# A change to a kernel

A Trainium2 kernel in raw Bass. Each change is traced through the code before it is run; then its result is given, and at the end why.

## The inputs

The reference program's inputs, by name, type and shape:

~~~text
x: float32 [2, 64, 96, 96]
L0_conv_n1_g: float32 [64]
L0_conv_n1_b: float32 [64]
L0_conv_w3: float32 [64, 1, 3, 3]
L0_conv_b3: float32 [64]
L0_conv_w5: float32 [64, 1, 5, 5]
L0_conv_b5: float32 [64]
L0_conv_w7: float32 [64, 1, 7, 7]
L0_conv_b7: float32 [64]
L0_conv_gate_w: float32 [64, 64]
L0_conv_gate_b: float32 [64]
L0_conv_proj_w: float32 [64, 64]
L0_conv_proj_b: float32 [64]
L0_conv_n2_g: float32 [64]
L0_conv_n2_b: float32 [64]
L0_conv_q_w: float32 [64, 64]
L0_conv_q_b: float32 [64]
L0_conv_k_w: float32 [64, 64]
L0_conv_k_b: float32 [64]
L0_conv_v_w: float32 [64, 64]
L0_conv_v_b: float32 [64]
~~~

## The kernel

This version passes the check below. Parts that the changes do not touch are left out, as marked.

~~~python
from contextlib import ExitStack
import numpy as np
import concourse.bass as bass
from concourse import mybir
F32 = mybir.dt.float32
F16 = mybir.dt.float16
ALU = mybir.AluOpType
ACT = mybir.ActivationFunctionType
AX = mybir.AxisListType
RMAX = bass.bass_isa.ReduceOp.max
B, C, H, W = 2, 64, 96, 96
P = 128
N = H * W
HR = H // 2
NHALF = HR * W
EPS = 1e-5
CH = 512
HCH = CH // 2
NCH = NHALF // CH
NBLK = N // CH
NPAIR = N // (2 * P)
NQT = CH // P
NVIS = NQT * NCH
GP = 4
NG = NPAIR // GP
NSLOT = 12
H_ACT, H_DVE = 2, 3
KW = 7
PAD = KW // 2
WINDOWS, GRP = 4, 32
WROWS = H // WINDOWS
WIN = WROWS + 2 * PAD
BIAS_ROW = WIN
XW = W + 2 * PAD
GROUPS, COLS = 4, 4
NK = C // GROUPS
NSET = NK // COLS
WN = WINDOWS * W
TAP_COLS = NK * KW
BAND_ROWS = 4
BAND_GROUPS = WROWS // BAND_ROWS
K_ROWS = KW + 1
AHEAD = 4
ROW_SUMS = 12
LASTS = NBLK - 1
DUMP_AFTER = (8, 9, 11, 12, 14, 15, 17, 18, 20, 21, 23, 25, 27, 29, 31, 33, 35, 35)
NDUMP = len(DUMP_AFTER)
DUMPS_SUMMED = 6
RECS = 8
SEEDED = (0, 1)
QK_TOP = 2.0 ** 14
ROUNDING = 1.0 + 2.0 ** -10
ONE = 2.0 ** 14
M_ROW = 1.0 / (ONE * 64)
def program(nc, x, x_rows, conv_w, per_row, per_channel, matrices, matrices_t, out):
    with ExitStack() as ctx:
        def sb(name, shape, dt=F32):
            return ctx.enter_context(nc.sbuf_tensor(name, shape, dt))
        def sem(name):
            return ctx.enter_context(nc.semaphore(name))
        def flat(t):
            return t.rearrange("p a b -> p (a b)")
        f_dram = nc.dram_tensor("f_scratch", (B, C, N), F32, kind="Internal").ap()
# ... lines 64 to 70 left out
        core = sb("core", [P, P])
        edges = sb("edges", [P, 4])
        wT = sb("wT", [P, 5, P])
        WG, WP, WV, WQ, WK = range(5)
# ... lines 75 to 79 left out
        N_XR, N_BANDS = B * NK * WINDOWS * XW, TAP_COLS * WROWS
        N_E, N_Q = NSLOT * 2 * CH, NHALF
# ... lines 82 to 84 left out
        E = arena[:, 0:N_E].rearrange("p (t s c) -> p t s c", s=NSLOT, t=2)
        QQ = arena[:, N_E:N_E + N_Q].bitcast(F16).rearrange("p (h n) -> p h n", h=2)
        KK = arena[:, N_E + N_Q:N_E + 2 * N_Q].bitcast(F16).rearrange("p (h n) -> p h n", h=2)
# ... lines 88 to 90 left out
        N_QS = 2 * 3 * CH // 2
        QS = arena2[:, 0:N_QS].bitcast(F16).rearrange("p (s k c) -> p s k c", s=2, k=3)
        accA = arena2[:, N_QS:N_QS + 2 * CH].rearrange("p (s c) -> p s c", s=2)
        accB = arena2[:, N_QS + 2 * CH:N_QS + 3 * CH]
        N_SHIFT, N_W = WROWS * GRP, GROUPS * TAP_COLS
# ... lines 96 to 113 left out
        QM = sb("QM", [P, 2, CH], F16)
        mseed = sb("mseed", [P, 2, CH])
        mxp = sb("mxp", [P, NQT, NCH])
        m4 = sb("m4", [P, NQT])
        negm = sb("negm", [P, NQT, P], F16)
        accS = sb("accS", [P, CH])
        accD = sb("accD", [P, 2, 2 * CH])
        pva = sb("pva", [P, HCH])
        pvb = sb("pvb", [P, HCH])
        pvt = sb("pvt", [P, HCH])
        rsum = sb("rsum", [P, HCH])
        rec = sb("rec", [P, HCH])
        xst = sb("xst", [P, 2, HCH])
        ot = sb("ot", [P, 2, HCH])
        V = vals[:].rearrange("p (t h c) -> p t h c", h=2, c=C)
        T = E[:, 0, 0:4, :]
        gs = E[:, 1, 0:4, :]
        QH, QL, KH, KL = QQ[:, 0, :], QQ[:, 1, :], KK[:, 0, :], KK[:, 1, :]
        ps = ctx.enter_context(nc.psum_tensor("ps", [P, 8, CH], F32))
        S_BANK, MX_BANK, ACC_BANK, SUM_BANK = 0, 4, 6, 7
        GS_PAIRS = 4
        STAT_BANK = 3
        STAT1_BANK = (7, 3)
        PROJ_BANK = 2
        prm_in = sem("prm_in")
        mat_in = sem("mat_in")
# ... lines 140 to 197 left out
        pv_free = sem("pv_free")
        adda_free = sem("adda_free")
        addb_free = sem("addb_free")
        accb_out = sem("accb_out")
        dumped = [sem("dumped0"), sem("dumped1")]
        sum_ready = sem("sum_ready")
        rs_ready = sem("rs_ready")
        rs_copied = sem("rs_copied")
        rec_ready = sem("rec_ready")
        pv_summed = sem("pv_summed")
        acc_free = sem("acc_free")
        xst_ready = [sem("xst_ready0"), sem("xst_ready1")]
        o_ready = sem("o_ready")
        o_stored = [sem("o_stored0"), sem("o_stored1")]
        QK_CHUNKS = [(0, 0)] + [(1, c) for c in range(NCH)] + [(0, c) for c in range(1, NCH)]
        ITEMS = QK_CHUNKS + [(2, g) for g in range(NCH)]
        LOOK = 3
        LATE = 2
        ITEM_BANK = (2, 3, 6)
        FIRST_MX = (0, 4)
        def looks_after(i):
            each = len(ITEMS) - LOOK - LATE
            return range(min(max(0, i - LOOK), each) * NVIS // each, min(max(0, i + 1 - LOOK), each) * NVIS // each)
        BESIDE = 2 * NSET - 2
        def conv_bank(s):
            return 4 if s >= BESIDE else 4 * (s % 2)
        def blk(b, j):
            return NBLK * b + j
        def slot_of(par, p):
            return (NPAIR * par + p) % NSLOT
        def is_seeded(b, p):
            return b in SEEDED and p % 2 == 1 and p >= 3
        SEEDS = sum(is_seeded(SEEDED[0], p) for p in range(NPAIR))
        def seeds_before(b, j, p):
            return SEEDS * (NBLK * SEEDED.index(b) + j) + sum(is_seeded(b, q) for q in range(p))
        def pair0(b, j):
            return NPAIR * blk(b, j)
        def dumps_before(b, j, g):
            return 16 * (NDUMP // 2 * (LASTS * b + j) + g // 2)
# ... lines 237 to 239 left out
            def load_x(b):
                for h in (0, 1):
                    sp.dma_start(xs[C * h:C * h + C, :], x[b, :, h * NHALF:(h + 1) * NHALF]).then_inc(x_ready, 16)
            def load_rows(b):
                for q in range(NSET):
                    at = slice(COLS * q, COLS * q + COLS)
                    sp.dma_start(xr[:, b, at, :, :], x_rows[b, :, at, :, :]).then_inc(xr_in[b][q], 16)
            def put_convolved(b, q):
                s = NSET * b + q
                sp.wait_ge(conv_out, s + 1)
                for h in range(COLS):
                    sp.dma_start(f_dram[b].rearrange("(h g q) (r n) -> q h r g n", h=COLS, g=GROUPS, r=WROWS)[q, h],
                                 evac[GRP * h:GRP * h + WROWS, s % 2, :, :]).then_inc(f_out[s % 2], 16)
            def written(s):
                sp.wait_ge(f_out[s % 2], 16 * COLS * (s // 2 + 1))
            def get_convolved(b, q):
                for half in (0, 1):
                    sp.dma_start(f[C * half + q:C * half + C:NSET, :], f_dram[b, q:C:NSET, half * NHALF:(half + 1) * NHALF]
                                 ).then_inc(f_in, 16)
# ... lines 259 to 282 left out
            def stage_queries(at, half):
                for part, of in ((0, QH), (1, QL)):
                    for h in (0, 1):
                        sp.dma_start(QS[C * h:C * h + C, half, part, :], of[C * half:C * half + C, bass.ds(at, CH)]
                                     ).then_inc(qs_in[half], 16)
            def stage_max_queries(at, half):
                for h in (0, 1):
                    sp.dma_start(QM[C * h:C * h + C, half, :], QH[C * half:C * half + C, bass.ds(at, CH)]
                                 ).then_inc(qm_in[half], 16)
            def first_queries(b):
                sp.wait_ge(hi_ready, 2 * NCH * b + 1)
                stage_max_queries(0, 0)
                stage_max_queries(0, 1)
                written(BESIDE)
                written(BESIDE + 1)
                sp.wait_ge(lo_ready, 2 * NCH * b + 1)
                stage_queries(0, 0)
            def pixels(at, half, h):
                return bass.ds(at + half * NHALF + h * HCH, HCH)
            def attend(b, i, par, store, queries=True, max_queries=True):
                n = blk(b, 2 * i + par)
                here, after, before = i * CH, (i + 1) * CH, (i - 1) * CH
                if not isinstance(i, int):
                    here, after, before = sp.snap(here), sp.snap(after), sp.snap(before)
                if queries:
                    if not (b == 0 and par == 0 and isinstance(i, int) and i == 0):
                        sp.wait_ge(s_ready, NPAIR * n)
                    stage_queries(after if par else here, 1 - par)
                if max_queries:
                    sp.wait_ge(mx_ready, NVIS * (n + 1))
                    stage_max_queries(after, par)
                if not (b == 0 and isinstance(i, int) and i == 0):
                    sp.wait_ge(o_ready, n)
                for h in (1, 0):
                    sp.dma_start(xst[C * h:C * h + C, par, :], x1[C * par:C * par + C, bass.ds(here + h * HCH, HCH)]
                                 ).then_inc(xst_ready[par], 16)
                if store:
                    store_out(b, i - 1, before, par)
            def store_out(b, i, at, par):
                sp.wait_ge(o_ready, blk(b, 2 * i + par) + 2)
                for h in (0, 1):
                    sp.dma_start(out[b, :, pixels(at, par, h)], ot[C * h:C * h + C, par, :]
                                 ).then_inc(o_stored[par], 16)
# ... lines 326 to 349 left out
        def _(pool):
# ... lines 351 to 357 left out
            nc.gpsimd.affine_select(out=band, in_=band, compare_op=ALU.not_equal, fill=1.0, base=0,
                                    pattern=[[-1, WROWS], [1, GRP]], channel_multiplier=-1).then_inc(pool_step, 1)
            pool.wait_ge(pool_step, 3)
            nc.gpsimd.affine_select(out=band, in_=band, compare_op=ALU.is_ge, fill=0.0, base=KW - 1,
                                    pattern=[[0, WROWS], [0, GRP]], channel_multiplier=-1).then_inc(pool_step, 1)
            pool.wait_ge(pool_step, 4)
            last = shifts[0:K_ROWS, :, BIAS_ROW]
            nc.gpsimd.affine_select(out=last, in_=last, compare_op=ALU.not_equal, fill=1.0, base=-KW,
                                    pattern=[[0, WROWS]], channel_multiplier=1).then_inc(shifts_ready, 1)
            pool.wait_ge(shifts_ready, 1)
            nc.gpsimd.affine_select(out=ident[:], in_=ident[:], compare_op=ALU.not_equal, fill=1.0, base=0,
                                    pattern=[[-1, P]], channel_multiplier=1).then_inc(const_ready, 1)
            nc.gpsimd.memset(one16[:], ONE).then_inc(const_ready, 1)
            nc.gpsimd.sem_inc(adda_free, NSLOT)
            pool.wait_ge(wstat_ready, 1)
            nc.gpsimd.partition_all_reduce(wmax[:], wstat[:], P, RMAX).then_inc(wmax_ready, 1)
            pool.wait_ge(core_ready, 1)
            for k in range(NSET):
                for e, w in enumerate((0, WINDOWS - 1)):
                    pool.wait_ge(rows_scaled, NK + COLS * (k + 1))
                    at = xr[:, 1, COLS * k:COLS * k + COLS, w, PAD:PAD + W]
                    nc.gpsimd.tensor_tensor(at, at, edges[:, e:e + 1].unsqueeze(2).to_broadcast([P, COLS, W]), ALU.mult
                                            ).then_inc(xr_ready, 1)
            def add_a(n, p):
                e = E[:, 0, slot_of(n % 2, p), :]
                pool.wait_ge(e_ready, NPAIR * n + p + 2)
                pool.wait_ge(adda_free, NSLOT + NPAIR * n + p)
                nc.gpsimd.tensor_tensor(accA[:, n % 2, :], accA[:, n % 2, :], e, ALU.add).then_inc(adda_free, 1)
            def first_a(n):
                pool.wait_ge(e_ready, NPAIR * n + 3)
                nc.gpsimd.tensor_tensor(accA[:, n % 2, :], E[:, 0, slot_of(n % 2, 0), :], E[:, 0, slot_of(n % 2, 1), :],
                                        ALU.add).then_inc(adda_free, 2)
            def dump(b, j, g):
                n, k = blk(b, j), g % 2
                at = slot_of(n % 2, 2 * g)
                pool.wait_ge(e_ready, NPAIR * n + 2 * g + 3)
                if g >= 2:
                    pool.wait_ge(dumped[k], dumps_before(b, j, g))
                    pool.dma_start(accD[:, k, :], E[:, 1, at:at + 2, :].rearrange("p s c -> p (s c)"), accum_op=ALU.add
                                   ).then_inc(dumped[k], 16)
                else:
                    if n:
                        pool.wait_ge(accb_out, n)
                    pool.dma_start(accD[:, k, :], E[:, 1, at:at + 2, :].rearrange("p s c -> p (s c)")).then_inc(dumped[k], 16)
            def total(n):
                pool.wait_ge(adda_free, NSLOT + NPAIR * (n + 1))
                pool.wait_ge(accb_out, n + 1)
                if n:
                    pool.wait_ge(rs_ready, n)
                nc.gpsimd.tensor_tensor(accS[:], accA[:, n % 2, :], accB[:], ALU.add).then_inc(sum_ready, 1)
            def fill_source(n):
                pool.wait_ge(m_ready, n + 1)
                nc.gpsimd.tensor_scalar(mseed[:, n % 2, :], QS[:, n % 2, 2, :], ONE * C, None, ALU.mult).then_inc(mseed_ready, 1)
            def attend(b, j):
                n = blk(b, j)
                fill_source(n)
                first_a(n)
                for p in range(2, NPAIR):
                    add_a(n, p)
                    if j < LASTS:
                        for g in range(NDUMP):
                            if DUMP_AFTER[g] == p:
                                dump(b, j, g)
                    if j and p == DUMPS_SUMMED + 2:
                        total(n - 1)
                    if j and p == 12:
                        pool.wait_ge(acc_free, 4 * n)
                        if n > 1:
                            pool.wait_ge(o_ready, n)
                        nc.gpsimd.tensor_tensor(pvt[:], pva[:], pvb[:], ALU.add).then_inc(pv_summed, 1)
                    if j and p == 33:
                        pool.wait_ge(rec_ready, RECS * n)
                        pool.wait_ge(pv_summed, n)
                        nc.gpsimd.tensor_tensor(pvt[:], pvt[:], rec[:], ALU.mult).then_inc(norm_done, 1)
            for b in range(B):
                for c in range(NCH):
                    pool.wait_ge(sig_ready, NCH * b + c + 1)
                    at = f[:, c * CH:(c + 1) * CH]
                    nc.gpsimd.tensor_tensor(at, at, gs[:, c % 3, :], ALU.mult).then_inc(fg_ready, 1)
                pool.wait_ge(spread_ready, b + 1)
                nc.gpsimd.partition_all_reduce(reach[:], spread[:], P, RMAX).then_inc(reach_ready, 1)
                for c, (which, chunk) in enumerate(QK_CHUNKS):
                    n = 2 * NCH * b + c
                    cols = slice(chunk * CH, (chunk + 1) * CH)
                    hi, lo = ((QH, QL), (KH, KL))[which]
                    pool.wait_ge(t_ready, n + 1)
                    pool.wait_ge(hi_ready, n + 1)
                    nc.gpsimd.tensor_tensor(lo[:, cols], T[:, c % 4, :], hi[:, cols], ALU.subtract).then_inc(lo_ready, 1)
                for j in range(NBLK):
                    attend(b, j)
                n = blk(b, NBLK - 1)
                if b + 1 < B:
                    total(n)
                else:
                    pool.wait_ge(acc_free, 4 * (n + 1))
                    pool.wait_ge(o_ready, n + 1)
                    nc.gpsimd.tensor_tensor(pvt[:], pva[:], pvb[:], ALU.add).then_inc(pv_summed, 1)
        @block.scalar
        def _(act):
            act.sem_inc(e_ready, 1)
            def exponentials(n, p):
                m = NPAIR * n + p
                buf = p % 2
                act.wait_ge(s_ready, m + 1)
                act.wait_ge(pv_free, m + 1)
                act.wait_ge(adda_free, m + 1)
                if m >= NSLOT:
# ... lines 465 to 467 left out
                        act.wait_ge(dumped[q // 2 % 2], dumps_before(b, j, q // 2) + 16)
                    else:
                        act.wait_ge(addb_free, NPAIR * b + q + 1)
                nc.scalar.activation(E[:, :, slot_of(n % 2, p), :],
                                     ps[:, S_BANK + 2 * buf:S_BANK + 2 * buf + 2, :],
                                     ACT.Exp, scale=bnd[:, 6:7]).then_inc(e_ready, 1)
            def move_pv(n, parts=((0, 0), (0, 1), (1, 0), (1, 1))):
                act.wait_ge(pv_free, NSLOT + NPAIR * (n + 1))
                if n:
                    act.wait_ge(pv_summed, n)
                for k, h in parts:
                    nc.scalar.activation((pva, pvb)[k][C * h:C * h + C, :],
                                         ps[C * k:C * k + C, ACC_BANK, h * HCH:(h + 1) * HCH], ACT.Copy).then_inc(acc_free, 1)
            def copy_row_sums(n, bank):
                act.wait_ge(rs_ready, n + 1)
                if n:
                    act.wait_ge(rec_ready, RECS * n)
                nc.scalar.activation(rsum[:], ps[:, bank, 0:HCH], ACT.Copy).then_inc(rs_copied, 1)
            def widen_maxima(n):
                act.wait_ge(m4_done, n + 1)
                if n:
                    act.wait_ge(mb_ready, n)
                nc.scalar.activation(negm[:], m4[:].unsqueeze(2).to_broadcast([P, NQT, P]), ACT.Copy, scale=-M_ROW
                                     ).then_inc(nm_ready, 1)
            def place_maxima(n):
                act.wait_ge(mb_ready, n + 1)
                nc.scalar.activation(QS[:, n % 2, 2, :], ps[:, S_BANK, :], ACT.Copy).then_inc(m_ready, 1)
            def seed(b, j, p):
                n = blk(b, j)
                act.wait_ge(mseed_ready, n + 1)
                act.wait_ge(e_ready, NPAIR * n + p)
                nc.scalar.activation(ps[:, S_BANK + 2:S_BANK + 4, :], mseed[:, n % 2, :].unsqueeze(1).to_broadcast([P, 2, CH]), ACT.Copy
                                     ).then_inc(seeded, 1)
            def attend(b, j):
                n = blk(b, j)
                for p in range(NPAIR):
                    exponentials(n, p)
                    if p == ROW_SUMS + 3 and j:
                        copy_row_sums(n - 1, S_BANK)
                    if p + 2 < NPAIR and is_seeded(b, p + 2):
                        seed(b, j, p + 2)
                    if p == 1 and j:
                        move_pv(n - 1, ((0, 0), (0, 1)))
                        act.wait_ge(acc_free, 4 * n - 1)
                        move_pv(n - 1, ((1, 0),))
                    if p == NPAIR - 3 and j + 1 < NBLK:
                        widen_maxima(n + 1)
                    if p == NPAIR - 1 and j + 1 < NBLK:
                        place_maxima(n + 1)
            def root(n):
                act.wait_ge(var_ready, n + 1)
                nc.scalar.activation(var[:, 1:2], var[:, 0:1], ACT.Sqrt).then_inc(root_ready, 1)
            def scale_rows(b, k):
                at = xr[:, b, k, :, PAD:PAD + W]
                nc.scalar.activation(at, at, ACT.Identity, bias=aff1[:, b, 1, k:k + 1], scale=aff1[:, b, 0, k:k + 1]
                                     ).then_inc(rows_scaled, 1)
            def take_bands(i):
                act.wait_ge(bands_ps, i + 1)
                nc.scalar.activation(bands[:, :, BAND_ROWS * i:BAND_ROWS * i + BAND_ROWS].rearrange("p m r -> p r m"),
                                     ps[:, i, 0:BAND_ROWS * TAP_COLS].rearrange("p (r m) -> p r m", r=BAND_ROWS), ACT.Copy
                                     ).then_inc(bands_out, 1)
# ... lines 529 to 535 left out
            for b in range(B):
                if b:
                    act.wait_ge(adda_free, NSLOT + pair0(b, 0) - GS_PAIRS)
                    act.wait_ge(addb_free, NPAIR * b - GS_PAIRS)
                for c in range(NCH):
                    n = NCH * b + c
                    act.wait_ge(gate_ready, n + 1)
                    if c >= 3:
                        act.wait_ge(fg_ready, n - 2)
                    nc.scalar.activation(gs[:, c % 3, :], ps[:, c % 2, :], ACT.Sigmoid,
                                         bias=prm[:, GB:GB + 1]).then_inc(sig_ready, 1)
                    if b and c in (1, 2):
                        move_pv(blk(b, 0) - 1, ((c - 1, 0), (c - 1, 1)))
                    if b and c == 3:
                        copy_row_sums(blk(b, 0) - 1, MX_BANK + 1)
                if b == 0:
                    act.wait_ge(conv_ps, BESIDE + 1)
                    act.wait_ge(f_out[BESIDE % 2], 16 * COLS * (BESIDE // 2))
                    nc.scalar.activation(evac[:, BESIDE % 2, :, :], ps[:, 4:8, 0:WN], ACT.Copy).then_inc(conv_out, 1)
                act.wait_ge(x1_spread, b + 1)
                nc.scalar.activation(spread[:, 1:2], spread[:, 1:2], ACT.Sqrt).then_inc(spread_ready, 1)
# ... lines 557 to 562 left out
                for i, (which, chunk) in enumerate(ITEMS):
# ... lines 564 to 566 left out
                    if which == 2:
                        act.wait_ge(v_ps, NCH * b + chunk + 1)
                        nc.scalar.activation(vals[:, chunk * CH:(chunk + 1) * CH], ps[:, bank, :], ACT.Copy).then_inc(v_out, 1)
                    else:
                        n = 2 * NCH * b + i
# ... lines 572 to 578 left out
                                             bias=plus, scale=by).then_inc(t_ready, 1)
                place_maxima(blk(b, 0))
                for j in range(NBLK):
                    attend(b, j)
                if b + 1 == B:
                    move_pv(blk(b, NBLK - 1))
        @block.vector
        def _(dve):
            steps = [0]
            def chain(ins):
                steps[0] += 1
                ins.then_inc(dve_step, 1)
                dve.wait_ge(dve_step, steps[0])
            dve.sem_inc(o_ready, 1)
            dve.sem_inc(mx_free, 1)
            def row_masks():
                chain(nc.vector.tensor_reduce(fold[:], ident[:].rearrange("p (g i) -> p i g", g=GROUPS), AX.X, ALU.add))
                nc.vector.tensor_reduce(edges[:, 0:1], fold[:, 0:PAD], AX.X, ALU.add)
                nc.vector.tensor_reduce(edges[:, 1:2], fold[:, WROWS + PAD:WIN], AX.X, ALU.add)
                chain(nc.vector.tensor_reduce(edges[:, 2:3], fold[:, PAD:PAD + WROWS], AX.X, ALU.add))
                chain(nc.vector.tensor_scalar(edges[:, 0:2], edges[:, 0:2], -1.0, 1.0, ALU.mult, ALU.add))
                nc.vector.tensor_scalar(core[:], ones[:], edges[:, 2:3], None, ALU.mult).then_inc(core_ready, 1)
            def joint_kernel():
                dve.wait_ge(cw_in, 16)
                r = slice(0, K_ROWS)
                chain(nc.vector.tensor_tensor(wsum[r, :], wraw[r, 0, :], wraw[r, 1, :], ALU.add))
                nc.vector.tensor_tensor(wsum[r, :], wsum[r, :], wraw[r, 2, :], ALU.add).then_inc(wsum_ready, 1)
            def weight_norms():
                dve.wait_ge(nat_in, 32)
                dve.wait_ge(prm_in, 16)
                for k in (0, 1):
                    nc.vector.tensor_reduce(wstat[:, k:k + 1], wnat[:, k, :], AX.X, ALU.add,
                                            apply_absolute_value=True)
                    nc.vector.tensor_reduce(wstat[:, 2 + k:3 + k], prm[:, QB + k:QB + k + 1], AX.X, ALU.max,
                                            apply_absolute_value=True)
                    last = nc.vector.tensor_reduce(wstat[:, 4 + k:5 + k], prm[:, G2 + k:G2 + k + 1], AX.X, ALU.max,
                                                   apply_absolute_value=True)
                last.then_inc(wstat_ready, 1)
# ... lines 617 to 638 left out
            def norm(n, gamma, beta):
                moments(n, 1.0 / P, gamma)
                nc.vector.scalar_tensor_tensor(out=aff[:, 1:2], in0=aff[:, 0:1], scalar=tot[:, 0:1], in1=prm[:, beta:beta + 1],
                                               op0=ALU.mult, op1=ALU.add).then_inc(aff_ready, 1)
            def row_stats(b):
                for k in range(NK):
                    if k % COLS == 0:
                        dve.wait_ge(xr_in[b][k // COLS], 16)
                    nc.vector.bn_stats(bn1[:, k, :], xr[:, b, k, :, PAD:PAD + W]).then_inc(bn1_done, 1)
                dve.wait_ge(bn1_done, NK * (b + 1))
                nc.vector.bn_aggr(mv[:], flat(bn1[:])).then_inc(st_in, 1)
            def row_norm(b):
                dve.wait_ge(rowp_in, 16)
                moments(b, 1.0 / H)
                chain(nc.vector.tensor_scalar(aff1[:, b, 0, :], rowp[:, 0, :], tot[:, 1:2], None, ALU.mult))
                nc.vector.scalar_tensor_tensor(out=aff1[:, b, 1, :], in0=aff1[:, b, 0, :], scalar=tot[:, 0:1],
                                               in1=rowp[:, 1, :], op0=ALU.mult, op1=ALU.add).then_inc(aff_ready, 1)
            def mask_rows(k):
                dve.wait_ge(rows_scaled, COLS * (k + 1))
                for e, w in enumerate((0, WINDOWS - 1)):
                    at = xr[:, 0, COLS * k:COLS * k + COLS, w, PAD:PAD + W]
                    nc.vector.tensor_scalar(at, at, edges[:, e:e + 1], None, ALU.mult).then_inc(xr_ready, 1)
            def take_convolved(s):
                dve.wait_ge(conv_ps, s + 1)
                if s >= 2:
                    dve.wait_ge(f_out[s % 2], 16 * COLS * (s // 2))
                nc.vector.tensor_copy(evac[:, s % 2, :, :], ps[:, conv_bank(s):conv_bank(s) + 4, 0:WN]).then_inc(conv_out, 1)
            def reduce_max(m, v, bank=MX_BANK):
                if v == 0 and m:
                    dve.wait_ge(m4_done, m // NVIS)
                dve.wait_ge(mx_ready, m + 1)
                nc.vector.reduce_max(flat(mxp[:])[:, v:v + 1], flat(ps[:, bank:bank + 2, :]), AX.X).then_inc(mx_free, 1)
            def maxima(n):
                dve.wait_ge(mx_free, 1 + NVIS * (n + 1))
                if n:
                    dve.wait_ge(nm_ready, n)
                nc.vector.reduce_max(m4[:], mxp[:], AX.X).then_inc(m4_done, 1)
            def add_b(b, n, p):
                e = E[:, 1, slot_of(n % 2, p), :]
                dve.wait_ge(e_ready, NPAIR * n + p + 2)
                if p == 1:
                    nc.vector.tensor_tensor(ps[:, SUM_BANK, :], E[:, 1, slot_of(n % 2, 0), :], e, ALU.add).then_inc(addb_free, 2)
                else:
                    dve.wait_ge(addb_free, NPAIR * b + p)
                    nc.vector.tensor_tensor(ps[:, SUM_BANK, :], ps[:, SUM_BANK, :], e, ALU.add).then_inc(addb_free, 1)
            def sum_dumps(b, j):
                n = blk(b, j)
                for k in (0, 1):
                    dve.wait_ge(dumped[k], dumps_before(b, j + 1, 0))
                chain(nc.vector.tensor_tensor(accD[:, 0, :], accD[:, 0, :], accD[:, 1, :], ALU.add))
                if n:
                    dve.wait_ge(sum_ready, n)
                nc.vector.tensor_tensor(accB[:], accD[:, 0, 0:CH], accD[:, 0, CH:2 * CH], ALU.add).then_inc(accb_out, 1)
            def sums_out(b, n):
                dve.wait_ge(addb_free, NPAIR * (b + 1))
                if n:
                    dve.wait_ge(sum_ready, n)
                nc.vector.tensor_copy(accB[:], ps[:, SUM_BANK, :]).then_inc(accb_out, 1)
                dve.wait_ge(accb_out, n + 1)
            def reciprocals(n, k):
                dve.wait_ge(rs_copied, n + 1)
                if n:
                    dve.wait_ge(norm_done, n)
                at = slice(k * HCH // RECS, (k + 1) * HCH // RECS)
                nc.vector.reciprocal(rec[:, at], rsum[:, at]).then_inc(rec_ready, 1)
            def move_last_pv(n):
                dve.wait_ge(pv_free, NSLOT + NPAIR * (n + 1))
                if n:
                    dve.wait_ge(pv_summed, n)
                nc.vector.tensor_copy(pvb[C:P, :], ps[C:P, ACC_BANK, HCH:CH]).then_inc(acc_free, 1)
            def sum_pv(n):
                dve.wait_ge(acc_free, 4 * (n + 1))
                dve.wait_ge(o_ready, n + 1)
                nc.vector.tensor_tensor(pvt[:], pva[:], pvb[:], ALU.add).then_inc(pv_summed, 1)
            def normalize(n):
                dve.wait_ge(rec_ready, RECS * (n + 1))
                dve.wait_ge(pv_summed, n + 1)
                nc.vector.tensor_tensor(pvt[:], pvt[:], rec[:], ALU.mult).then_inc(norm_done, 1)
            def write_out(b, j):
                n = blk(b, j)
                done = (b * (NBLK // 2) + j // 2) * 32
                dve.wait_ge(norm_done, n + 1)
                dve.wait_ge(xst_ready[j % 2], done + 32)
                dve.wait_ge(o_stored[j % 2], done + 32)
                nc.vector.scalar_tensor_tensor(out=ot[:, j % 2, :], in0=pvt[:], scalar=prm[:, VB:VB + 1],
                                               in1=xst[:, j % 2, :], op0=ALU.add, op1=ALU.add).then_inc(o_ready, 1)
            def attend(b, j):
                n = blk(b, j)
                if j:
                    move_last_pv(n - 1)
                for p in range(NPAIR):
                    if p < NPAIR - AHEAD:
                        if j + 1 < NBLK:
                            if j:
                                reduce_max(NVIS * (n + 1) + AHEAD + p, AHEAD + p)
                            else:
                                v = p + p // 8
                                reduce_max(NVIS * (n + 1) + v, v)
                    elif j + 2 < NBLK:
                        v = p - (NPAIR - AHEAD)
                        reduce_max(NVIS * (n + 2) + v, v)
                    if j == LASTS and p + 1 < NPAIR:
                        add_b(b, n, p + 1)
                    if j and p == DUMPS_SUMMED:
                        sum_dumps(b, j - 1)
                    if j == 0 and p < NPAIR - AHEAD and p % 8 == 7:
                        reduce_max(NVIS * (n + 1) + p + p // 8 + 1, p + p // 8 + 1)
                    if p == NPAIR - AHEAD - 1 and j + 1 < NBLK:
                        maxima(n + 1)
                    if j:
                        if ROW_SUMS + 5 <= p < ROW_SUMS + 5 + 2 * RECS and p % 2:
                            reciprocals(n - 1, (p - ROW_SUMS - 5) // 2)
                        if p == 35:
                            write_out(b, j - 1)
                if j == LASTS:
                    sums_out(b, n)
# ... lines 755 to 768 left out
            for b in range(B):
                def x1_stats(c):
                    dve.wait_ge(x1_ready, NCH * b + c + 1)
                    at = x1[:, c * CH:(c + 1) * CH]
                    nc.vector.bn_stats(bn[:, c, :], at).then_inc(bn_done, 1)
                for c in range(NCH):
# ... lines 775 to 778 left out
                    at = x1[:, c * CH:(c + 1) * CH]
                    nc.vector.scalar_tensor_tensor(out=at, in0=ps[:, PROJ_BANK + c % 2, :], scalar=prm[:, PB:PB + 1],
                                                   in1=xs[:, c * CH:(c + 1) * CH], op0=ALU.add,
                                                   op1=ALU.add).then_inc(x1_ready, 1)
                    if c:
                        x1_stats(c - 1)
                    if b and c in (4, 5):
                        for k in range(RECS // 2 * (c - 4), RECS // 2 * (c - 3)):
                            reciprocals(blk(b, 0) - 1, k)
                    if b and c == 6:
                        sum_pv(blk(b, 0) - 1)
                        normalize(blk(b, 0) - 1)
                    if b and c == 7:
                        write_out(b - 1, NBLK - 1)
                x1_stats(NCH - 1)
                dve.wait_ge(bn_done, NCH * (b + 1))
                nc.vector.bn_aggr(mv[:], flat(bn[:])).then_inc(st_in, 1)
                nc.vector.tensor_reduce(spread[:, 0:1], flat(bn[:])[:, 1:NCH * 6:3], AX.X, ALU.max, apply_absolute_value=True)
                nc.vector.tensor_reduce(spread[:, 1:2], flat(bn[:])[:, 2:NCH * 6:3], AX.X, ALU.max).then_inc(x1_spread, 1)
                norm(B + b, G2, B2)
                def normalize_x1(first, last):
                    at = slice(first * CH, last * CH)
                    nc.vector.tensor_scalar(f[:, at], x1[:, at], aff[:, 0:1], aff[:, 1:2], ALU.mult, ALU.add).then_inc(h_dve, 1)
# ... lines 802 to 821 left out
                    kc, qt = divmod(c, NQT)
                    reduce_max(NVIS * blk(b, 0) + c, NCH * qt + kc, FIRST_MX[c % 2])
                maxima(blk(b, 0))
                for j in range(NBLK):
                    attend(b, j)
            n = blk(B - 1, NBLK - 1)
            dve.wait_ge(rs_ready, n + 1)
            dve.wait_ge(norm_done, n)
            nc.vector.reciprocal(rec[:], ps[:, MX_BANK + 1, 0:HCH]).then_inc(rec_ready, RECS)
            normalize(n)
            write_out(B - 1, NBLK - 1)
        @block.tensor
        def _(pe):
            pe.sem_inc(pv_free, NSLOT)
            def stats(n, of, bank=STAT_BANK, between=None):
                pe.wait_ge(st_in, n + 1)
                nc.tensor.matmul(ps[:, bank, 0:2], of[:], mv[:], start=True, stop=True).then_inc(st_ps, 1)
                if between is not None:
                    between()
                pe.wait_ge(st_in, n + 2)
                nc.tensor.matmul(ps[:, bank, 2:3], of[:], dev[:, 1:2], start=True, stop=True).then_inc(st_ps, 1)
            def scores(par, p, peers, seeds=None):
                if peers is not None:
                    pe.wait_ge(e_ready, peers + 1)
                keys = slice(p * P, (p + 1) * P)
                terms = ((KH[:, keys], 0), (KL[:, keys], 0), (KH[:, keys], 1), (one16[:], 2))
                if seeds is not None:
                    pe.wait_ge(seeded, seeds)
                    terms = terms[:3]
                for k, (of, part) in enumerate(terms):
                    for t in (0, 1):
                        rows = slice(C * t, C * t + C)
                        a = nc.tensor.matmul(ps[:, S_BANK + 2 * (p % 2) + t, :], of[rows], QS[rows, par, part, :],
                                             start=(k == 0 and seeds is None), stop=(k == len(terms) - 1),
                                             skip_group_check=True)
                a.then_inc(s_ready, 1)
            def weigh(par, p, n):
                pe.wait_ge(e_ready, n + 2)
                for t in (0, 1):
                    a = nc.tensor.matmul(ps[C * t:C * t + C, ACC_BANK, :], V[:, p, t, :], E[:, t, slot_of(par, p), :],
                                         start=(p == 0), stop=(p == NPAIR - 1), skip_group_check=True)
                a.then_inc(pv_free, 1)
            def max_scores(half, qt, kc, m, bank=MX_BANK):
                for t in (0, 1):
                    rows = slice(C * t, C * t + C)
                    a = nc.tensor.matmul(ps[:, bank + t, :], QM[rows, half, qt * P:(qt + 1) * P],
                                         KH[rows, kc * CH:(kc + 1) * CH], start=True, stop=True)
                a.then_inc(mx_ready, 1)
            def spread_maxima(n):
                pe.wait_ge(nm_ready, n + 1)
                for q in range(NQT):
                    for h in (0, 1):
                        a = nc.tensor.matmul(ps[C * h:C * h + C, S_BANK, q * P:(q + 1) * P], negm[:, q, 0:C], ident16[:],
                                             start=True, stop=True)
                a.then_inc(mb_ready, 1)
            def row_sums_of_parts(n, bank):
                pe.wait_ge(accb_out, n + 1)
                for h in (0, 1):
                    nc.tensor.matmul(ps[C * h:C * h + C, bank, 0:HCH], ones[:, 0:C],
                                     accB[:, h * HCH:(h + 1) * HCH], start=True, stop=False)
                pe.wait_ge(adda_free, NSLOT + NPAIR * (n + 1))
                for h in (0, 1):
                    a = nc.tensor.matmul(ps[C * h:C * h + C, bank, 0:HCH], ones[:, 0:C],
                                         accA[:, n % 2, h * HCH:(h + 1) * HCH], start=False, stop=True)
                a.then_inc(rs_ready, 1)
            def row_sums(n, bank):
                pe.wait_ge(sum_ready, n + 1)
                for h in (0, 1):
                    a = nc.tensor.matmul(ps[C * h:C * h + C, bank, 0:HCH], ones[:, 0:C],
                                         accS[:, h * HCH:(h + 1) * HCH], start=True, stop=True)
                a.then_inc(rs_ready, 1)
            def attend(b, i, par, first=False, looks=2):
                j = 2 * i + par
                n = blk(b, j)
                n0 = pair0(b, j)
                staged = (b * NCH + i + par + 1) * 64
                max_staged = (b * NCH + i + par + 1) * 32
                ahead_staged = (b * NCH + i + 2) * 32
                def visit(p):
                    if p < NPAIR - AHEAD:
                        if looks:
                            v = p + (p // 8 if first else AHEAD)
                            pe.wait_ge(mx_free, NVIS * (n + 1) + v + 1)
                            max_scores(1 - par, v // NCH, v % NCH, NVIS * (n + 1) + v)
                    elif looks == 2:
                        v = p - (NPAIR - AHEAD)
                        pe.wait_ge(mx_free, NVIS * (n + 2) + v + 1)
                        max_scores(par, v // NCH, v % NCH, NVIS * (n + 2) + v)
                for p in range(0, NPAIR, 2):
                    if p == 0 and looks:
                        pe.wait_ge(qm_in[1 - par], max_staged)
                    if p == NPAIR - AHEAD and looks == 2:
                        pe.wait_ge(qm_in[par], ahead_staged)
                    visit(p)
                    if p + 2 < NPAIR:
                        if p == ROW_SUMS + 2 and not first:
                            pe.wait_ge(rs_copied, n)
                        scores(par, p + 2, n0 + p + 1)
                        scores(par, p + 3, n0 + p + 2, seeds_before(b, j, p + 4) if is_seeded(b, p + 3) else None)
                    elif looks:
                        pe.wait_ge(m_ready, n + 2)
                        pe.wait_ge(qs_in[1 - par], staged)
                        scores(1 - par, 0, n0 + p + 1)
                        scores(1 - par, 1, n0 + p + 2)
                    visit(p + 1)
                    if p == 0 and not first:
                        pe.wait_ge(acc_free, 4 * n)
                    weigh(par, p, n0 + p)
                    if p == ROW_SUMS and not first:
                        pe.wait_ge(e_ready, n0 + p + 4)
                        row_sums(n - 1, S_BANK)
                    if p == NPAIR - 4 and looks:
                        pe.wait_ge(e_ready, n0 + p + 4)
                        spread_maxima(n + 1)
                    if first and looks and p < NPAIR - AHEAD and p % 8 == 6:
                        v = p + 1 + p // 8 + 1
                        pe.wait_ge(mx_free, NVIS * (n + 1) + v + 1)
                        max_scores(1 - par, v // NCH, v % NCH, NVIS * (n + 1) + v)
                    weigh(par, p + 1, n0 + p + 1)
# ... lines 941 to 955 left out
            def convolve(b, q, taps=range(KW)):
                s = NSET * b + q
                if 0 in taps:
                    pe.wait_ge(xr_ready, 2 * (s + 1))
                    if s >= 2:
                        pe.wait_ge(conv_out, s if s > BESIDE else s - 1)
                for dx in taps:
                    for g in range(GROUPS):
# ... lines 964 to 987 left out
                def gate(c):
                    n = NCH * b + c
                    if c >= 2:
                        pe.wait_ge(sig_ready, n - 1)
                    nc.tensor.matmul(ps[:, c % 2, :], wT[:, WG, :], f[:, c * CH:(c + 1) * CH], start=True,
                                     stop=True).then_inc(gate_ready, 1)
# ... lines 994 to 1015 left out
                def block0_maxima(c):
                    kc, qt = divmod(c, NQT)
                    if c == 0:
                        pe.wait_ge(qm_in[0], 32 * (NCH * b + 1))
                    if qt == 0:
                        pe.wait_ge(hi_ready, 2 * NCH * b + kc + 2)
                    if c >= 2:
                        pe.wait_ge(mx_free, NVIS * blk(b, 0) + c)
                    max_scores(0, qt, kc, NVIS * blk(b, 0) + c, FIRST_MX[c % 2])
# ... lines 1025 to 1064 left out
def kernel(**inputs):
# ... lines 1066 to 1069 left out
    both = ("n2_g", "n2_b", "gate_b", "proj_b", "v_b", "q_b", "k_b")
    columns = [np.tile(raw[n], 2)[:, None] for n in both]
    def by_slot(a, axis):
        shape = a.shape[:axis] + (COLS, GROUPS, NSET) + a.shape[axis + 1:]
        return np.moveaxis(a.reshape(shape), (axis + 1, axis + 2, axis), (axis, axis + 1, axis + 2)).reshape(
            a.shape[:axis] + (GROUPS, NK) + a.shape[axis + 1:])
    rows = np.zeros((B, GROUPS, GRP, NK, WINDOWS, XW), np.float32)
# ... lines 1077 to 1097 left out
    for name, a in given.items():
        arrays[f"in_{name}"] = a = np.ascontiguousarray(a)
        args.append(nc.dram_tensor(f"in_{name}", a.shape, mybir.dt.from_np(a.dtype), kind="ExternalInput").ap())
    out = nc.dram_tensor("out", (B, C, N), F32, kind="ExternalOutput").ap()
# ... lines 1102 to 1105 left out
~~~

## The check

Each version is built for the chip and then run in the instruction-level simulator with its race detector on. The run must end, and the outputs must be finite and agree with the reference within bounds. A version can fail by a data race, a semaphore race, a deadlock, NaN or inf, wrong values, a read of memory that it has not written, or a refusal by the build. The simulator fills memory that was never written with NaN and refuses most reads of bytes that still belong to an earlier tile. The race detector takes semaphore waits and drains, with what follows from them, as order. Queue order serves between TensorE's matmuls and transposes, except in the row-tile case below; on another engine it does not order a compute instruction's write after an earlier compute instruction's read, whatever the distance. It also counts as data races, when nothing orders them, two engines on one PSUM bank and 32-partition quadrant, reads included; two matmuls from different row tiles of one tiling mode into one bank and quadrant; and two Pool instructions in which different Q7 cores both read or both write the same 16 partitions, the cores being counted from each operand's start partition. A wait on an engine's compute instruction covers its earlier compute instructions. Most reads of SBUF or PSUM bytes last written under another tensor's name are refused, padding included.

## Change 1, to the kernel above

~~~diff
--- before.py
+++ after.py
@@ -118,8 +118,8 @@
         negm = sb("negm", [P, NQT, P], F16)
         accS = sb("accS", [P, CH])
         accD = sb("accD", [P, 2, 2 * CH])
-        pva = sb("pva", [P, HCH])
-        pvb = sb("pvb", [P, HCH])
+        pvc = sb("pvc", [P, 2, HCH])
+        pvx = sb("pvx", [P, HCH])
         pvt = sb("pvt", [P, HCH])
         rsum = sb("rsum", [P, HCH])
         rec = sb("rec", [P, HCH])
@@ -130,7 +130,8 @@
         gs = E[:, 1, 0:4, :]
         QH, QL, KH, KL = QQ[:, 0, :], QQ[:, 1, :], KK[:, 0, :], KK[:, 1, :]
         ps = ctx.enter_context(nc.psum_tensor("ps", [P, 8, CH], F32))
-        S_BANK, MX_BANK, ACC_BANK, SUM_BANK = 0, 4, 6, 7
+        S_BANK, MX_BANK, ACC_BANK = 0, 4, 6
+        SUM_BANK = MX_BANK
         GS_PAIRS = 4
         STAT_BANK = 3
         STAT1_BANK = (7, 3)
@@ -205,7 +206,9 @@
         rs_copied = sem("rs_copied")
         rec_ready = sem("rec_ready")
         pv_summed = sem("pv_summed")
+        acc_copied = sem("acc_copied")
         acc_free = sem("acc_free")
+        pv_turned = sem("pv_turned")
         xst_ready = [sem("xst_ready0"), sem("xst_ready1")]
         o_ready = sem("o_ready")
         o_stored = [sem("o_stored0"), sem("o_stored1")]
@@ -420,14 +423,9 @@
                                 dump(b, j, g)
                     if j and p == DUMPS_SUMMED + 2:
                         total(n - 1)
-                    if j and p == 12:
-                        pool.wait_ge(acc_free, 4 * n)
-                        if n > 1:
-                            pool.wait_ge(o_ready, n)
-                        nc.gpsimd.tensor_tensor(pvt[:], pva[:], pvb[:], ALU.add).then_inc(pv_summed, 1)
                     if j and p == 33:
                         pool.wait_ge(rec_ready, RECS * n)
-                        pool.wait_ge(pv_summed, n)
+                        pool.wait_ge(pv_summed, 2 * n)
                         nc.gpsimd.tensor_tensor(pvt[:], pvt[:], rec[:], ALU.mult).then_inc(norm_done, 1)
             for b in range(B):
                 for c in range(NCH):
@@ -445,13 +443,8 @@
                     nc.gpsimd.tensor_tensor(lo[:, cols], T[:, c % 4, :], hi[:, cols], ALU.subtract).then_inc(lo_ready, 1)
                 for j in range(NBLK):
                     attend(b, j)
-                n = blk(b, NBLK - 1)
                 if b + 1 < B:
-                    total(n)
-                else:
-                    pool.wait_ge(acc_free, 4 * (n + 1))
-                    pool.wait_ge(o_ready, n + 1)
-                    nc.gpsimd.tensor_tensor(pvt[:], pva[:], pvb[:], ALU.add).then_inc(pv_summed, 1)
+                    total(blk(b, NBLK - 1))
         @block.scalar
         def _(act):
             act.sem_inc(e_ready, 1)
@@ -471,13 +464,15 @@
                 nc.scalar.activation(E[:, :, slot_of(n % 2, p), :],
                                      ps[:, S_BANK + 2 * buf:S_BANK + 2 * buf + 2, :],
                                      ACT.Exp, scale=bnd[:, 6:7]).then_inc(e_ready, 1)
-            def move_pv(n, parts=((0, 0), (0, 1), (1, 0), (1, 1))):
+            def move_pv(n):
                 act.wait_ge(pv_free, NSLOT + NPAIR * (n + 1))
                 if n:
-                    act.wait_ge(pv_summed, n)
-                for k, h in parts:
-                    nc.scalar.activation((pva, pvb)[k][C * h:C * h + C, :],
-                                         ps[C * k:C * k + C, ACC_BANK, h * HCH:(h + 1) * HCH], ACT.Copy).then_inc(acc_free, 1)
+                    act.wait_ge(pv_summed, 2 * n)
+                nc.scalar.activation(flat(pvc[:]), ps[:, ACC_BANK, :], ACT.Copy).then_inc(acc_copied, 1)
+            def turn_pv(n):
+                act.wait_ge(acc_free, n + 1)
+                for h in (0, 1):
+                    nc.scalar.activation(pvx[C * h:C * h + C, :], pvc[C - C * h:2 * C - C * h, h, :], ACT.Copy).then_inc(pv_turned, 1)
             def copy_row_sums(n, bank):
                 act.wait_ge(rs_ready, n + 1)
                 if n:
@@ -507,9 +502,9 @@
                     if p + 2 < NPAIR and is_seeded(b, p + 2):
                         seed(b, j, p + 2)
                     if p == 1 and j:
-                        move_pv(n - 1, ((0, 0), (0, 1)))
-                        act.wait_ge(acc_free, 4 * n - 1)
-                        move_pv(n - 1, ((1, 0),))
+                        move_pv(n - 1)
+                    if p == 4 and j:
+                        turn_pv(n - 1)
                     if p == NPAIR - 3 and j + 1 < NBLK:
                         widen_maxima(n + 1)
                     if p == NPAIR - 1 and j + 1 < NBLK:
@@ -544,8 +539,10 @@
                         act.wait_ge(fg_ready, n - 2)
                     nc.scalar.activation(gs[:, c % 3, :], ps[:, c % 2, :], ACT.Sigmoid,
                                          bias=prm[:, GB:GB + 1]).then_inc(sig_ready, 1)
-                    if b and c in (1, 2):
-                        move_pv(blk(b, 0) - 1, ((c - 1, 0), (c - 1, 1)))
+                    if b and c == 1:
+                        move_pv(blk(b, 0) - 1)
+                    if b and c == 4:
+                        turn_pv(blk(b, 0) - 1)
                     if b and c == 3:
                         copy_row_sums(blk(b, 0) - 1, MX_BANK + 1)
                 if b == 0:
@@ -582,6 +579,7 @@
                     attend(b, j)
                 if b + 1 == B:
                     move_pv(blk(b, NBLK - 1))
+                    turn_pv(blk(b, NBLK - 1))
         @block.vector
         def _(dve):
             steps = [0]
@@ -701,18 +699,18 @@
                     dve.wait_ge(norm_done, n)
                 at = slice(k * HCH // RECS, (k + 1) * HCH // RECS)
                 nc.vector.reciprocal(rec[:, at], rsum[:, at]).then_inc(rec_ready, 1)
-            def move_last_pv(n):
-                dve.wait_ge(pv_free, NSLOT + NPAIR * (n + 1))
-                if n:
-                    dve.wait_ge(pv_summed, n)
-                nc.vector.tensor_copy(pvb[C:P, :], ps[C:P, ACC_BANK, HCH:CH]).then_inc(acc_free, 1)
+            def add_pv(n):
+                dve.wait_ge(acc_copied, n + 1)
+                nc.vector.tensor_tensor(flat(pvc[:]), ps[:, ACC_BANK + 1, :], flat(pvc[:]), ALU.add).then_inc(acc_free, 1)
             def sum_pv(n):
-                dve.wait_ge(acc_free, 4 * (n + 1))
+                dve.wait_ge(pv_turned, 2 * (n + 1))
                 dve.wait_ge(o_ready, n + 1)
-                nc.vector.tensor_tensor(pvt[:], pva[:], pvb[:], ALU.add).then_inc(pv_summed, 1)
+                for h in (0, 1):
+                    at = slice(C * h, C * h + C)
+                    nc.vector.tensor_tensor(pvt[at, :], pvc[at, h, :], pvx[at, :], ALU.add).then_inc(pv_summed, 1)
             def normalize(n):
                 dve.wait_ge(rec_ready, RECS * (n + 1))
-                dve.wait_ge(pv_summed, n + 1)
+                dve.wait_ge(pv_summed, 2 * (n + 1))
                 nc.vector.tensor_tensor(pvt[:], pvt[:], rec[:], ALU.mult).then_inc(norm_done, 1)
             def write_out(b, j):
                 n = blk(b, j)
@@ -725,7 +723,7 @@
             def attend(b, j):
                 n = blk(b, j)
                 if j:
-                    move_last_pv(n - 1)
+                    add_pv(n - 1)
                 for p in range(NPAIR):
                     if p < NPAIR - AHEAD:
                         if j + 1 < NBLK:
@@ -739,6 +737,8 @@
                         reduce_max(NVIS * (n + 2) + v, v)
                     if j == LASTS and p + 1 < NPAIR:
                         add_b(b, n, p + 1)
+                    if j and p == 10:
+                        sum_pv(n - 1)
                     if j and p == DUMPS_SUMMED:
                         sum_dumps(b, j - 1)
                     if j == 0 and p < NPAIR - AHEAD and p % 8 == 7:
@@ -782,6 +782,8 @@
                                                    op1=ALU.add).then_inc(x1_ready, 1)
                     if c:
                         x1_stats(c - 1)
+                    if b and c == 2:
+                        add_pv(blk(b, 0) - 1)
                     if b and c in (4, 5):
                         for k in range(RECS // 2 * (c - 4), RECS // 2 * (c - 3)):
                             reciprocals(blk(b, 0) - 1, k)
@@ -825,6 +827,8 @@
                 for j in range(NBLK):
                     attend(b, j)
             n = blk(B - 1, NBLK - 1)
+            add_pv(n)
+            sum_pv(n)
             dve.wait_ge(rs_ready, n + 1)
             dve.wait_ge(norm_done, n)
             nc.vector.reciprocal(rec[:], ps[:, MX_BANK + 1, 0:HCH]).then_inc(rec_ready, RECS)
@@ -858,8 +862,11 @@
             def weigh(par, p, n):
                 pe.wait_ge(e_ready, n + 2)
                 for t in (0, 1):
-                    a = nc.tensor.matmul(ps[C * t:C * t + C, ACC_BANK, :], V[:, p, t, :], E[:, t, slot_of(par, p), :],
-                                         start=(p == 0), stop=(p == NPAIR - 1), skip_group_check=True)
+                    for r in (0, 1):
+                        rows = slice(C * r, C * r + C)
+                        a = nc.tensor.matmul(ps[C * t:C * t + C, ACC_BANK + r, :], V[rows, p, t, :],
+                                             E[rows, t, slot_of(par, p), :], start=(p == 0), stop=(p == NPAIR - 1),
+                                             skip_group_check=True)
                 a.then_inc(pv_free, 1)
             def max_scores(half, qt, kc, m, bank=MX_BANK):
                 for t in (0, 1):
@@ -925,7 +932,7 @@
                         scores(1 - par, 1, n0 + p + 2)
                     visit(p + 1)
                     if p == 0 and not first:
-                        pe.wait_ge(acc_free, 4 * n)
+                        pe.wait_ge(acc_free, n)
                     weigh(par, p, n0 + p)
                     if p == ROW_SUMS and not first:
                         pe.wait_ge(e_ready, n0 + p + 4)
~~~

### Trace

1. The diff, hunk by hunk.
 - `pva`, `pvb` become `pvc [P,2,HCH]` and `pvx [P,HCH]`.
 - `SUM_BANK` moves from 7 to 4.
 - New semaphores are `acc_copied` and `pv_turned`.
 - Pool loses both `pvt` sums and waits for `pv_summed` at `2 * n`.
 - ACT `move_pv` copies all of bank 6 to `pvc`, and `turn_pv` crosses partitions into `pvx`. They run at p==1 and p==4, at c==1 and c==4, and at the end.
 - DVE gets `add_pv` (bank 7 plus `pvc`) and a two-part `sum_pv`, called at block start, at p==10, in the x1 loop and in the tail.
 - PE `weigh` splits the contraction into two 64-row tiles, banks 6 and 7. PE waits for `acc_free` at n.

2. Sizes: NPAIR = 36, NVIS = 36, NBLK = 18, LASTS = 17. Removed SBUF is 2 KiB per partition and added is 3 KiB, so growth is 1 KiB. The total cannot be formed from the printed lines.

3. Does the split `weigh` put two row tiles into one bank? The output is `ps[C * t:C * t + C, ACC_BANK + r, :]`: r=0 always writes bank 6 and r=1 bank 7. The Trainium skill's PSUM page makes different row tiles in one bank and quadrant a collision; the `+ r` keeps them apart. `start=(p == 0)` clears one bank over the quadrants written, 0-1 for t=0 and 2-3 for t=1, so no clear reaches another open group. Operands `V[rows, p, t, :]` and `E[rows, ...]` share start partition 0 or 64, outputs start at 0 or 64, and N is 512 fp32, one bank. The increment rides the last of four matmuls; TensorE matmuls complete in program order (TensorE page). Legal and ordered.

4. Do the values agree? Old: `pvt[0:64]` is bank 6 partitions 0:64 plus 64:128 for columns 0:256, and `pvt[64:128]` the same for columns 256:512. New: `pvc` is bank 6 plus bank 7, the full contraction. `turn_pv` h=0 gives `pvx[0:64] = pvc[64:128, 0]`; h=1 gives `pvx[64:128] = pvc[0:64, 1]`. `sum_pv` adds `pvc[0:64, 0]` and `pvc[64:128, 1]`. Both halves match.

5. Is bank 4 free for `add_b` in block 17? The lookahead for block n+1 runs only under `if j + 1 < NBLK` or `if j == 0`, and that for n+2 only under `elif j + 2 < NBLK`, so DVE consumes no maxima in block 17. The first write is at p=0, `add_b(b, n, 1)`. The earlier reads are DVE's own `reduce_max`, and queue order does not order a write after a read there. At j=16, `maxima(17)` executes `dve.wait_ge(mx_free, 1 + NVIS * (n + 1))`, which covers every such read. PE's writes precede those reads through `mx_ready`.

6. Does anything overwrite bank 4 before `sums_out` reads it? Later PE users are `block0_maxima` with `FIRST_MX` 4 in batch 1. The preceding row sums need `accb_out` directly, or `sum_ready`, whose `total` waits for `accb_out` at n+1. That follows the bank 4 copy. Row sums themselves go to bank 5. Printed order closes it.

7. Bank 7 now holds the second product for all blocks. Printed users are `STAT1_BANK` (7 for its first entry) and convolutions on banks 4 to 7, including `BESIDE` sets 6 and 7. `first_queries` needs both sets `written` before the first queries are staged, hence before scores and `weigh`. In batch 1 the DVE read at x1 c==2 precedes its `f` normalization, which feeds the projections before block 18's `weigh`. Bank 6 is copied at ACT c==1, earlier than later sigmoids in the same queue.

8. Steady block n=5, counts. PE's last `weigh` of block 4 brings `pv_free` to 12+180. ACT `move_pv(4)` waits for that value and `pv_summed` 8, reached in block 4. `acc_copied` becomes 5; `add_pv(4)` waits for 5 and brings `acc_free` to 5; PE p==0 waits for 5. `turn_pv(4)` waits for 5 and brings `pv_turned` to 10; `sum_pv(4)` waits for 10 and `o_ready` 5, which is 1 plus write-outs 0 to 3. `pv_summed` becomes 10; Pool p==33 waits for 10. Each of these semaphores now has one incrementing engine.

9. Could the new cross waits close a cycle inside a block? DVE waits at block start for ACT p==1. Scores 0 and 1 of that block were issued by PE at the end of the preceding block. `seed` for pair 3 comes before `move_pv` and needs Pool's `fill_source`, which follows Pool's previous block; that needs only DVE work already issued. PE scores 2 and 3 precede the `acc_free` wait. ACT p==4 needs score 4, after `weigh(0)`, which needs only `add_pv`. DVE reaches p==10 after reductions for p=0 to 10, so PE's visits 0 to 3 are satisfied. In block 17 `add_b` up to pair 11 is issued before `sum_pv`. No cycle there.

10. Buffer reuse. ACT rewrites `pvc` after `pv_summed`, which covers `sum_pv`'s reads, and `sum_pv` itself waited for `pv_turned`. ACT rewrites `pvx` after `acc_free` of a later DVE instruction than the previous `sum_pv`. DVE's read of its own `pvc` result is ordered through `acc_free`, `turn_pv`, `pv_turned`. `pvt` is overwritten after `o_ready`, which covers the last `write_out`. `add_pv` has one PSUM input; `sum_pv` inputs start in one quadrant.

11. Batch boundary, n=17. ACT c==1 copies; DVE c==2 adds; ACT c==4 turns after its sigmoid; DVE c==6 sums. ACT at c==4 waits for DVE x1 c==2, which needs projection 2 from PE. `gate(6)` needs `sig_ready` through sigmoid 4, already issued; `gate(7)` needs sigmoid 5, which is held. A cycle would require projection 2 behind `gate(7)` in PE's queue. The projection loop and its interleaving are left out, so this stays open. Any unprinted `acc_free` wait likewise cannot be tested.

12. Tail: `move_pv(35)`, `turn_pv(35)`, `add_pv(35)`, `sum_pv(35)`. `o_ready` 36 comes from `write_out(34)` at p==35; `normalize` waits for `pv_summed` 72, its exact final count. Bank 5's final read is unaffected. This closes.

13. Weighing: no printed line fails. The riskiest new access is `add_b` writing bank 4, closed by `maxima`'s wait on `mx_free`; the remaining risk is the unseen gate and projection order at the batch boundary, which would appear as a deadlock. The forecast is a pass.

Verdict before the run: it passes the check (chance of passing: 80 in 100).

### Result

The version passed the check. It also gave the right result on a Trainium2 chip.

## Why change 1 passed

A near version failed with a data race:

~~~text
RaceCondition: Serialization hazard (Pool instruction with Q7 core 4 reading SBUF partitions 64-79 then Pool instruction with Q7 core 0 reading SBUF partitions 64-79): the earlier instruction is Pool instruction #127 and engine Pool is only synchronized with Pool instructions through #125 when the current instruction issues; two Q7 cores both reading, or both writing, the same 16 SBUF partitions at the same time can corrupt data and hang the Pool engine (seen on trn2 hardware). Make the Pool engine wait for the earlier instruction's completion before it issues the current one.
Earlier instruction:
[cut]
~~~

From that version to this one:

~~~diff
--- before.py
+++ after.py
@@ -412,11 +412,4 @@
                 pool.wait_ge(m_ready, n + 1)
                 nc.gpsimd.tensor_scalar(mseed[:, n % 2, :], QS[:, n % 2, 2, :], ONE * C, None, ALU.mult).then_inc(mseed_ready, 1)
-            def fold_pv(n):
-                pool.wait_ge(pv_turned, 2 * (n + 1))
-                if n:
-                    pool.wait_ge(o_ready, n + 1)
-                for h in (0, 1):
-                    at = slice(C * h, C * h + C)
-                    nc.gpsimd.tensor_tensor(pvt[at, :], pvc[at, h, :], pvx[at, :], ALU.add).then_inc(pv_summed, 1)
             def attend(b, j):
                 n = blk(b, j)
@@ -431,6 +424,4 @@
                     if j and p == DUMPS_SUMMED + 2:
                         total(n - 1)
-                    if j and p == 12:
-                        fold_pv(n - 1)
                     if j and p == 33:
                         pool.wait_ge(rec_ready, RECS * n)
@@ -453,9 +444,6 @@
                 for j in range(NBLK):
                     attend(b, j)
-                n = blk(b, NBLK - 1)
                 if b + 1 < B:
-                    total(n)
-                else:
-                    fold_pv(n)
+                    total(blk(b, NBLK - 1))
         @block.scalar
         def _(act):
@@ -750,4 +738,6 @@
                     if j == LASTS and p + 1 < NPAIR:
                         add_b(b, n, p + 1)
+                    if j and p == 10:
+                        sum_pv(n - 1)
                     if j and p == DUMPS_SUMMED:
                         sum_dumps(b, j - 1)
@@ -839,4 +829,5 @@
             n = blk(B - 1, NBLK - 1)
             add_pv(n)
+            sum_pv(n)
             dve.wait_ge(rs_ready, n + 1)
             dve.wait_ge(norm_done, n)
~~~

The place most open to failure is the two-part sum of `pvc` and `pvx` into `pvt`. The near version ran it on Pool, in `fold_pv`: for h = 1, `pvt[at, :]`, `pvc[at, h, :]` and `pvx[at, :]` start at partition 64, so Q7 core 0 reads partitions 64-79. An operand starting at 0 and spanning all 128 partitions gives those partitions to core 4. The message names just that: core 4, then core 0, reading 64-79, with Pool synchronized only through #125 while the earlier instruction is #127. The pair is not named; likely it is a full-width instruction such as `add_a`'s, followed by the h = 1 half. `fold_pv`'s waits are on `pv_turned` and `o_ready`, not on Pool's own work.

The deciding rule, from the message and the check: two Pool instructions whose different cores both read, or both write, the same 16 partitions need a wait or an explicit drain between them.

In this version `sum_pv` on VectorE does all these sums: the near diff adds calls at `if j and p == 10:` and in the tail, beside the call at `if b and c == 6:`. Pool's printed work from `attend` on starts at partition 0, for example `pvt[:], pvt[:], rec[:]`, so its core map stays the same. On VectorE both inputs of each half start at the same partition, as the Trainium skill's VectorE page asks.

The trace in hindsight. The forecast was right. Steps 3, 8 and 10 decided it: row tiles in separate banks, counts that balance, buffers ordered. Step 1 notes that Pool loses the sums, but no step names the Q7 core rule.

False in step 9: "that needs only DVE work already issued"; Pool's block also waits on ACT, through `e_ready` and `m_ready`. Also "which needs only `add_pv`": `weigh(0)` waits for `e_ready` too. Those ACT increments come earlier, so the conclusion stands.

Steps 6, 7 and 11 lean on left-out PE lines; step 11 says so. The pass settles step 11's gate order and its unseen `acc_free` waits in the simulator, and the chip run gave the right result. The near message supports no fault in this version.

To carry over. When half-partition arithmetic is placed on Pool beside full-width Pool work, map Q7 cores from each operand's start partition and look for a Pool wait between the two; moving the halves to VectorE removes that overlap, but check there that both SBUF inputs start in one quadrant.
